# A change to a kernel

A Trainium2 kernel in raw Bass. Each change is traced through the code before it is run; then its result is given, and at the end why.

## The inputs

From the reference program:

~~~python
kernel_name = 'mk_decoder_preln_d2_seqx_r4_9b2c69'
~~~

The reference program's inputs, by name, type and shape:

~~~text
x: float32 [32, 112, 256]
ctx_1024: float32 [32, 375, 256]
L0_attn_Wq: float32 [256, 256]
L0_attn_bq: float32 [256]
L0_attn_Wk: float32 [256, 256]
L0_attn_bk: float32 [256]
L0_attn_Wv: float32 [256, 256]
L0_attn_bv: float32 [256]
L0_attn_Wu: float32 [256, 256]
L0_attn_bu: float32 [256]
L0_attn_Wo: float32 [256, 256]
L0_attn_bo: float32 [256]
L0_attn_scale: float32 [256]
L0_xattn_Wq: float32 [256, 256]
L0_xattn_bq: float32 [256]
L0_xattn_Wk: float32 [256, 256]
L0_xattn_bk: float32 [256]
L0_xattn_Wv: float32 [256, 256]
L0_xattn_bv: float32 [256]
L0_xattn_Wo: float32 [256, 256]
L0_xattn_bo: float32 [256]
L0_ffn_ln1_weight: float32 [256]
L0_ffn_ln1_bias: float32 [256]
L0_ffn_ln2_weight: float32 [256]
L0_ffn_ln2_bias: float32 [256]
L0_ffn_qkv_weight: float32 [512, 256]
L0_ffn_proj_weight: float32 [256, 256]
L0_ffn_router_weight: float32 [256, 8]
L0_ffn_moe_w1: float32 [8, 256, 1024]
L0_ffn_moe_w2: float32 [8, 1024, 256]
L1_attn_w_gate: float32 [512, 256]
L1_attn_w_down: float32 [256, 512]
L1_attn_w_a: float32 [256, 256]
L1_attn_w_i: float32 [256, 256]
L1_attn_w_v: float32 [256, 256]
L1_attn_decay_bias: float32 [256]
L1_attn_g_pre: float32 [256]
L1_attn_g_post: float32 [256]
L1_xattn_Wq: float32 [256, 512]
L1_xattn_Wkv: float32 [256, 1024]
L1_xattn_null_kv: float32 [2, 64]
L1_xattn_ln_q_g: float32 [512]
L1_xattn_ln_q_b: float32 [512]
L1_xattn_ln_out_g: float32 [512]
L1_xattn_ln_out_b: float32 [512]
L1_xattn_Wout: float32 [512, 256]
L1_ffn_weight_int8: int8 [256, 256]
L1_ffn_weight_scale: float32 [256, 1]
L1_ffn_bias: float32 [256]
~~~

## The kernel

This version passes the check below. Parts that the changes do not touch are left out, as marked.

~~~python
from contextlib import ExitStack, contextmanager
import concourse.bass as bass
from concourse import mybir
FP32 = mybir.dt.float32
BF16 = mybir.dt.bfloat16
I32 = mybir.dt.int32
I8 = mybir.dt.int8
ALU = mybir.AluOpType
ACT = mybir.ActivationFunctionType
AX = mybir.AxisListType
P = 128
NB, S, D = 32, 112, 256
T = 375
DC = D // P
TC, TN = 3, 125
TOK = NB * S
NT = TOK // P
NE, CAP, F = 8, 1120, 1024
ROWS = NE * CAP
@contextmanager
def semaphores(nc, prefix):
    made = []
    def sem(name):
        made.append(nc.alloc_semaphore(name=prefix + name))
        return made[-1]
    yield sem
    nc.clear_and_free_semaphores(made)
# ... lines 28 to 34 stand in the diff
            q = p - lag
            kk, pp = k + q // unroll, q % unroll
# ... lines 37 to 42 stand in the diff
        step(s // unroll, s % unroll)
    if last > first:
        with eng.Fori(first, last) as k:
            for p in range(unroll):
                step(k, p)
    for s in range(n, n + most):
        step(s // unroll, s % unroll)
class Chain:
    def __init__(self, eng, sem):
        self.eng, self.sem, self.n = eng, sem, 0
    def begin(self):
        if self.n:
            self.eng.sem_clear(self.sem)
        self.n = 0
    def link(self, ins):
        self.n += 1
        ins.then_inc(self.sem, 1)
        self.eng.wait_ge(self.sem, self.n)
def rsqrt(nc, ch, y, v, t, ti):
    ch.link(nc.vector.tensor_scalar(ti, v.bitcast(I32), 1, None, ALU.logical_shift_right))
    ch.link(nc.vector.tensor_scalar(y.bitcast(I32), ti, -1.0, float(0x5F3759DF), ALU.mult, ALU.add))
    for _ in range(3):
        ch.link(nc.vector.scalar_tensor_tensor(t, y, -0.5, y, ALU.mult, ALU.mult))
        ch.link(nc.vector.tensor_tensor(t, t, v, ALU.mult))
        ch.link(nc.vector.scalar_tensor_tensor(y, t, 1.5, y, ALU.add, ALU.mult))
class Norm:
    def __init__(self, nc, sb, name, n, rows, eps):
        self.nc, self.eps, self.rows = nc, eps, rows
        self.st = sb(f"{name}_st", [n, rows, 6])
        self.mv = sb(f"{name}_mv", [n, rows, 2])
        self.ve = sb(f"{name}_ve", [n, rows])
        self.rs = sb(f"{name}_rs", [n, rows])
        self.t = sb(f"{name}_t", [n, rows])
        self.ti = sb(f"{name}_ti", [n, rows], I32)
    def stats(self, ch, src):
        nc = self.nc
        for r in range(self.rows):
            last = nc.vector.bn_stats(self.st[:, r, :], src(r))
        ch.link(last)
        for r in range(self.rows):
            last = nc.vector.bn_aggr(self.mv[:, r, :], self.st[:, r, :])
        ch.link(last)
        self.finish(ch)
# ... lines 86 to 95 stand in the diff
class TokenRows:
    def __init__(self, nc, sb, name, eps=1e-5, parts=8):
        self.nc, self.parts = nc, parts
# ... lines 99 to 113 stand in the diff
        per = NB // self.parts
# ... lines 115 to 125 stand in the diff
        return self.x[:, b] if isinstance(b, int) else self.x[:, bass.ds(b, 1)].rearrange("s b n -> s (b n)")
    def normed(self, b, out):
        m = self.norm
        mean = m.mv[:, b, 0:1] if isinstance(b, int) else m.mv[:, bass.ds(b, 1), 0]
        scale = m.rs[:, b:b + 1] if isinstance(b, int) else m.rs[:, bass.ds(b, 1)]
        return self.nc.vector.tensor_scalar(out, self.batch(b), mean, scale, ALU.subtract, ALU.mult)
def constants(nc, keep):
# ... lines 133 to 139 left out
    c["before"] = sb("before", [P, P])
    c["first"] = sb("first", [P, NE])
# ... lines 142 to 146 left out
class ConstantsMaker:
    def __init__(self, nc, c, g, made):
        self.nc, self.c, self.g, self.made, self.n = nc, c, g, made, 0
    def link(self, ins):
        self.n += 1
        ins.then_inc(self.made, 1)
        self.g.wait_ge(self.made, self.n)
    def select(self, ap, compare, fill, base, step, length, per_partition):
        self.link(self.nc.gpsimd.affine_select(out=ap, in_=ap, compare_op=compare, fill=fill, base=base,
                                               pattern=[[step, length]], channel_multiplier=per_partition))
# ... lines 157 to 160 left out
    def first(self):
# ... lines 162 to 168 left out
    def others(self):
# ... lines 170 to 173 left out
        self.link(iota(c["first"][:], pattern=[[-1, NE]], base=NE, channel_multiplier=0, allow_small_or_imprecise_dtypes=True))
# ... lines 175 to 181 left out
def linear_attention(nc, rows, x_in, x_out, w, c):
    N2 = 2 * S
    UN = NB // 2
    with ExitStack() as own:
        sb = lambda n, s, d=FP32: own.enter_context(nc.sbuf_tensor("la_" + n, s, d))
        pb = lambda n: own.enter_context(nc.psum_tensor("la_ps_" + n, [P, 512], FP32))
        sem = own.enter_context(semaphores(nc, "la_"))
# ... lines 189 to 192 left out
        scale = sb("scale", [P, DC])
        half_scale = sb("half_scale", [P, DC])
        bvo = {m: sb("bb" + m, [S, 2, D]) for m in "vo"}
        rows.stage(sem, x_in, x_out)
        xn = sb("xn", [S, 2, D])
# ... lines 198 to 220 left out
        xb_done, xn_done, t_done, xnT_done = sem("xb_done"), sem("xn_done"), sem("t_done"), sem("xnT_done")
# ... lines 222 to 224 left out
        e_done = two("e_done")
        em_done = two("em_done")
# ... lines 227 to 233 stand in the diff
        def after(k, p, eng, s, per=1, back=1):
            if isinstance(k, int) and item(k, p) < back:
                return
# ... lines 237 to 243 stand in the diff
                sp.dma_start(bias[m][:], w["b" + m].rearrange("(c p) -> p c", p=P),
                             allow_slow_non_contiguous=True).then_inc(weights, 16)
            sp.dma_start(scale[:], w["scale"].rearrange("(c p) -> p c", p=P),
                             allow_slow_non_contiguous=True).then_inc(weights, 16)
# ... lines 248 to 253 stand in the diff
                sp.dma_start(dst.rearrange("b s n -> s b n"), rows.batch(2 * item(k, p), 2)).then_inc(rows.stored, 16)
            if x_out is not None:
                pipeline(sp, UN, [(store, 2)])
                sp.wait_ge(rows.stored, 16 * UN)
        @block.gpsimd
        def _(g):
            ConstantsMaker(nc, c, g, others_made).others()
            g.wait_ge(weights, 16 * 13)
            def biased(k, p):
                g.wait_ge(xn_done, item(k, p) + 1)
                x = rows.batch(2 * item(k, p), 2)
                nc.gpsimd.tensor_tensor(x, x, bvo["o"][:], ALU.add).then_inc(xb_done, 1)
            pipeline(g, UN, [(biased, 0)])
# ... lines 267 to 277 stand in the diff
            def elu(k, p, dst, e, done, ps, b, elu_done):
                dve.wait_ge(done, item(k, p) + 1)
                ch.link(nc.vector.tensor_scalar(e[:], e[:], 1.0, -1.0, ALU.min, ALU.add))
# ... lines 281 to 284 left out
            def elu_k(k, p):
                ch.begin()
# ... lines 287 to 289 left out
            def elu_q(k, p):
                ch.begin()
# ... lines 292 to 302 left out
            def products(k, p):
# ... lines 304 to 325 left out
            def gate(k, p):
# ... lines 327 to 329 left out
                for i in range(DC):
                    last = nc.vector.scalar_tensor_tensor(gT[:, i], su[:, p, i], half_scale[:, i:i + 1], oT[:, i],
                                                          ALU.mult, ALU.mult)
                last.then_inc(g_done, 1)
            def root(k, p):
                ch.begin()
                if later(k) or p > 0:
                    dve.wait_ge(x2_done[1 - p], k + p)
                dve.wait_ge(ss_done, item(k, p) + 1)
                ch.link(nc.vector.tensor_copy(ss[:], ps_o[0:S, 2 * N2:2 * N2 + 2]))
                rsqrt(nc, ch, rr[:], ss[:], rt[:], rti[:])
# ... lines 341 to 343 left out
            def residual(k, p):
                dve.wait_ge(y_done, item(k, p) + 1)
                dve.wait_ge(ssc_done, item(k, p) + 1)
                dve.wait_ge(xb_done, item(k, p) + 1)
                for b in range(2):
                    x = rows.batch(2 * item(k, p) + b)
# ... lines 350 to 357 stand in the diff
            def transposed(k, p):
                pe.wait_ge(xn_done, item(k, p) + 1)
                after(k, p, pe, xnT_done)
                for i in range(DC):
                    for b in range(2):
                        last = nc.tensor.transpose(ps_t[:, i * N2 + b * S:i * N2 + (b + 1) * S],
                                                   xn[:, b, i * P:(i + 1) * P], c["ident"][0:S, 0:S])
# ... lines 365 to 375 left out
            def values(k, p):
                pe.wait_ge(xnT_done, item(k, p) + 1)
                if not (isinstance(k, int) and item(k, p) == 0):
                    pe.wait_ge(x2_done[1 - p], k + p)
# ... lines 380 to 384 left out
            def energy(b):
                def fn(k, p):
                    pe.wait_ge(eluk_done, item(k, p) + 1)
                    pe.wait_ge(qm_done, item(k, p) + 1)
                    for i in range(DC):
                        if not (isinstance(k, int) and item(k, p) == 0 and b == 0):
                            pe.wait_ge(em_done[i], 2 * item(k, p) + b)
                        nc.tensor.matmul(ps_e[i][0:S, 0:4 * S], kT[:, p, i, b * S:(b + 1) * S],
                                         qm[:, p, i, b].rearrange("p j n -> p (j n)"),
                                         start=True, stop=True).then_inc(e_done[i], 1)
                return fn
            def weighted(b):
                def fn(k, p):
                    pe.wait_ge(vs_done, item(k, p) + 1)
                    after(k, p, pe, oT_done)
                    after(k, p, pe, ssc_done)
                    for i in range(DC):
                        pe.wait_ge(em_done[i], 2 * item(k, p) + b + 1)
                        for j in range(4):
                            last = nc.tensor.matmul(ps_o[32 * j:32 * j + 32, i * N2 + b * S:i * N2 + (b + 1) * S],
                                                    v_s[:, p, b, i * P + 32 * j:i * P + 32 * j + 32], en[:, i, j],
                                                    start=True, stop=True, skip_group_check=True)
                        last.then_inc(r_done, 1)
                return fn
            def output(k, p):
# ... lines 410 to 419 left out
                        last = nc.tensor.matmul(ps_v[0:S, b * D:(b + 1) * D], gT[:, i, b * S:(b + 1) * S],
                                                wt["o"][:, i], start=i == 0, stop=i == DC - 1)
# ... lines 422 to 429 stand in the diff
                act.wait_ge(t_done, item(k, p) + 1)
                after(k, p, act, v_done)
# ... lines 432 to 440 left out
            def gates(k, p):
                act.wait_ge(u_done, item(k, p) + 1)
                after(k, p, act, su_done)
                for i in range(DC):
                    last = nc.scalar.activation(th_u[:, i], ps_u[:, i * N2:(i + 1) * N2], ACT.Tanh,
                                                bias=half_bu[:, i:i + 1], scale=0.5)
# ... lines 447 to 450 left out
            def values(k, p):
                act.wait_ge(vb_done, item(k, p) + 1)
                after(k, p, act, vs_done)
                nc.scalar.activation(th_v[:], v_b[:], ACT.Tanh, scale=0.5).then_inc(tv_done, 1)
            def squares(k, p):
                act.wait_ge(r_done, 4 * item(k, p) + 4)
                after(k, p, act, g_done)
                nc.scalar.activation(oT[:].rearrange("p c n -> p (c n)"), ps_o[:, 0:2 * N2], ACT.Copy).then_inc(oT_done, 1)
                act.wait_ge(oT_done, item(k, p) + 1)
# ... lines 460 to 465 stand in the diff
def cross_attention(nc, rows, x_in, ctx, x_out, w, c):
    H, DH = 16, 16
# ... lines 468 to 471 left out
    with ExitStack() as own:
        sb = lambda n, s, d=FP32: own.enter_context(nc.sbuf_tensor("ca_" + n, s, d))
        sem = own.enter_context(semaphores(nc, "ca_"))
# ... lines 475 to 481 left out
        xn = sb("xn", [S, D])
# ... lines 483 to 489 left out
        rs = sb("rs", [TN, TC, H])
# ... lines 491 to 493 left out
        rows.stage(sem, x_in, x_out)
# ... lines 495 to 499 left out
        xn_done, t_done, xcT_done, kq_done, kT_done, qm_done, v_done, vb_done, qb_done = (
            sem(m) for m in ("xn_done", "t_done", "xcT_done", "kq_done", "kT_done", "qm_done", "v_done", "vb_done", "qb_done"))
# ... lines 502 to 505 left out
        chain = sem("chain")
        def n(k, p):
            return 2 * k + p
        def after(k, p, eng, s):
            if not (isinstance(k, int) and n(k, p) == 0):
                eng.wait_ge(s, n(k, p))
        block = own.enter_context(nc.Block())
        @block.sync
        def _(sp):
            rows.load(sp, x_in)
# ... lines 516 to 522 left out
            def load(k, p):
                if later(k):
                    sp.wait_ge(t_done, n(k, p) - 1)
                sp.dma_start(ct[:, p], ctx[n(k, p)].rearrange("(c t) n -> t c n", c=TC)).then_inc(c_ready[p], 16)
            def store(k, p):
                sp.wait_ge(y_done, n(k, p) + 1)
                sp.dma_start(x_out[n(k, p)], rows.batch(n(k, p))).then_inc(rows.stored, 16)
            pipeline(sp, NB, [(load, 0), (store, 4)])
            sp.wait_ge(rows.stored, 16 * NB)
# ... lines 532 to 540 stand in the diff
            def values(k, p):
                dve.wait_ge(v_done, n(k, p) + 1)
# ... lines 543 to 553 left out
            def shifted(k, p):
                halves = [top(0, i, k, p) for i in range(DC)]
                after(k, p, dve, av_done[0])
                for i, (scores, low) in enumerate(halves):
# ... lines 558 to 566 left out
            def summed(t):
                def fn(k, p):
                    ch.begin()
                    dve.wait_ge(fold_done[t], n(k, p) + 1)
                    after(k, p, dve, vn_done[t])
                    ch.link(nc.vector.tensor_reduce(rs[:, t], folded[:, t], AX.X, ALU.add))
                    nc.vector.reciprocal(rs[:, t], rs[:, t]).then_inc(sum_done[t], 1)
                return fn
            def residual(k, p):
# ... lines 576 to 578 left out
            pipeline(dve, NB, [(residual, 4), (shifted, 2), (summed(2), 3), (tops(1), 2), (summed(0), 2), (norm, 0), (tops(2), 2),
                               (summed(1), 2), (values, 1)])
        @block.tensor
        def _(pe):
            pe.wait_ge(weights, 16 * 8)
            def transposed(k, p):
# ... lines 585 to 591 left out
                pe.wait_ge(xn_done, n(k, p) + 1)
                for i, bank in enumerate((bank_a, bank_b)):
                    last = nc.tensor.transpose(bank[:, T:T + S], xn[:, i * P:(i + 1) * P], c["ident"][0:S, 0:S])
                last.then_inc(t_done, 1)
            def project(k, p):
                pe.wait_ge(xcT_done, n(k, p) + 1)
                for o, bank in enumerate((bank_c, bank_a)):
                    for m, lo, hi in (("k", 0, T), ("q", T, T + S)):
                        for i in range(DC):
                            last = nc.tensor.matmul(bank[:, lo:hi], wt[m][:, i, o * P:(o + 1) * P], xcT[:, i, lo:hi],
# ... lines 602 to 633 left out
            def weighted(t):
                def fn(k, p):
                    if t == 0:
                        after(k, p, pe, y_done)
                    pe.wait_ge(vn_done[t], n(k, p) + 1)
                    for i in range(DC):
                        for j in range(4):
                            for e in range(2):
                                m = 4 * i + j
                                last = nc.tensor.matmul(bank_d[32 * j:32 * j + 32, i * S:(i + 1) * S],
                                                        vm[:, t, m, 32 * e:32 * e + 32],
                                                        es[:, t, (2 * m + e) * S:(2 * m + e + 1) * S],
                                                        start=t == 0 and i == 0 and e == 0, stop=t == TC - 1 and e == 1,
                                                        skip_group_check=True)
                    last.then_inc(av_done[t], 1)
                return fn
            def output(k, p):
# ... lines 651 to 654 left out
            pipeline(pe, NB, [(scores(0), 2), (weighted(0), 3), (transposed, 1), (weighted(1), 3), (scores(1), 2), (project, 1),
                              (weighted(2), 3), (scores(2), 2), (project_v, 1), (output, 3)])
        @block.scalar
        def _(act):
            act.wait_ge(weights, 16 * 8)
            act.wait_ge(bias_scaled, 1)
            def exps(k, p):
# ... lines 662 to 666 left out
            def exps_at(t):
                def fn(k, p):
                    after(k, p, act, av_done[t])
                    for i in range(DC):
                        act.wait_ge(neg_done[i], TC * n(k, p) + t + 1)
                        for h in range(HC):
                            a = HC * i + h
                            last = nc.scalar.activation(es[:, t, a * S:(a + 1) * S], ps_s[0:TN, 2 * i + h // 4, h % 4 * S:(h % 4 + 1) * S],
                                                        ACT.Exp, bias=nm[:, t, a:a + 1])
                        last.then_inc(freed[i], 1)
                return fn
            def copy_a(k, p):
# ... lines 679 to 681 left out
            def copy_t(k, p):
# ... lines 683 to 687 left out
            def copy_kq(k, p):
# ... lines 689 to 691 left out
                for o, bank in enumerate((bank_c, bank_a)):
                    last = nc.scalar.activation(qb[:, o], bank[:, T:T + S], ACT.Identity, bias=bias["q"][:, o:o + 1], scale=DH ** -0.5)
                last.then_inc(qb_done, 1)
                if later(k):
                    act.wait_ge(s_done[1], TC * (n(k, p) - 1))
# ... lines 697 to 703 stand in the diff
            g.wait_ge(vm_zero, 1)
            g.wait_ge(weights, 16 * 8)
            def mask_q(k, p):
# ... lines 707 to 713 left out
            def biased(k, p):
                g.wait_ge(xn_done, n(k, p) + 1)
                nc.gpsimd.tensor_tensor(rows.batch(n(k, p)), rows.batch(n(k, p)), bo[:], ALU.add).then_inc(xb_done, 1)
            def fold(t):
                def fn(k, p):
                    if t == 0:
                        g.wait_ge(exp_done[0], n(k, p) + 1)
                    else:
                        g.wait_ge(freed[1], 2 * n(k, p) + t)
                    after(k, p, g, sum_done[t])
                    heads = es[:, t].rearrange("t (h n) -> t h n", h=H)
                    nc.gpsimd.tensor_tensor(folded[:, t], heads[:, :, 0:HALF], heads[:, :, HALF:S], ALU.add).then_inc(fold_done[t], 1)
                return fn
            def normalized(t):
                def fn(k, p):
                    g.wait_ge(sum_done[t], n(k, p) + 1)
                    g.wait_ge(vb_done, n(k, p) + 1)
                    after(k, p, g, av_done[t])
                    for e in range(2):
                        pair = lambda a: a.rearrange("t (m e n) -> t m e n", e=2, n=DH)[:, :, e]
                        last = nc.gpsimd.tensor_tensor(
                            vm[:, t, :, 48 * e:48 * e + DH], pair(vb[:, p, t]),
                            rs[:, t].rearrange("t (m e) -> t m e", e=2)[:, :, e].unsqueeze(2).to_broadcast([TN, H // 2, DH]),
# ... lines 737 to 743 stand in the diff
    SEQ = P // B
    with ExitStack() as own:
        sb = lambda n, s, d=FP32: own.enter_context(nc.sbuf_tensor("ma_" + n, s, d))
        pb = lambda n: own.enter_context(nc.psum_tensor("ma_ps_" + n, [P, 512], FP32))
        sem = own.enter_context(semaphores(nc, "ma_"))
# ... lines 749 to 755 left out
        xn = sb("xn", [P, 2, D])
# ... lines 757 to 764 left out
        rs = sb("rs", [P, 2, 2 * G])
# ... lines 766 to 785 left out
        hid_done, xn_done, t_done, lnT_done, qk_done, v_done, kb_done, q_done, km_done, vz_done = (
            sem(m) for m in ("hid_done", "xn_done", "t_done", "lnT_done", "qk_done", "v_done", "kb_done", "q_done", "km_done", "vz_done"))
# ... lines 788 to 791 left out
        chain = sem("chain")
# ... lines 793 to 796 left out
        def after(k, p, eng, s, back=1):
            if not (isinstance(k, int) and n(k, p) < back):
                eng.wait_ge(s, n(k, p) - back + 1)
# ... lines 800 to 806 left out
        def _(sp):
            for i in range(7):
                if i:
                    sp.wait_ge(x_loaded, 16 * i)
                sp.dma_start(x[:, 4 * i:4 * i + 4], x_in.rearrange("(p t) n -> p t n", t=NT)[:, 4 * i:4 * i + 4]).then_inc(x_loaded, 16)
# ... lines 812 to 834 left out
        def _(dve):
            V = nc.vector
            ch = Chain(dve, chain)
            def first(k, p):
                ch.begin()
# ... lines 840 to 843 left out
                if p == 3:
                    n1.finish(ch)
                    ch.link(V.tensor_tensor(v2[:], n1.rs[:], n1.rs[:], ALU.mult))
                    ch.link(V.tensor_tensor(v2[:], v2[:], n1.mv[:, :, 1], ALU.mult))
                    ch.link(V.tensor_scalar(v2[:], v2[:], 1e-5, None, ALU.add))
                    rsqrt(nc, ch, rs2[:], v2[:], n1.t[:], n1.ti[:])
            def normed(k, p):
                n1.apply(p, at(hid, k, p), at(x, k, p)).then_inc(hid_done, 1)
            def normed_again(k, p):
                dve.wait_ge(hid_done, n(k, p) + 1)
                after(k, p, dve, t_done, 2)
                V.tensor_scalar(xn[:, p % 2], at(hid, k, p), rs2[:, p:p + 1], None, ALU.mult).then_inc(xn_done, 1)
# ... lines 856 to 869 left out
            def summed(k, p):
                ch.begin()
                dve.wait_ge(exp_done, n(k, p) + 1)
                ch.link(V.tensor_reduce(rs[:, p % 2], es[:, p % 2].rearrange("q (h n) -> q h n", n=SEQ), AX.X, ALU.add))
                V.reciprocal(rs[:, p % 2], rs[:, p % 2]).then_inc(sum_done, 1)
            def residual(k, p):
# ... lines 876 to 879 left out
            def third(k, p):
                ch.begin()
                dve.wait_ge(ha_done, n(k, p) + 1)
                n3.gather(ch, p, ha[:, p])
                if p == 3:
                    n3.finish(ch)
# ... lines 886 to 891 left out
            pipeline(dve, NT, [(mask_v, 6), (routed, 14), (largest, 7), (residual, 10), (shifted, 7), (normed, 4), (third, 10),
                               (normed_again, 4), (first, 0), (summed, 7)], 4)
        @block.tensor
        def _(pe):
# ... lines 896 to 906 left out
            def transposed(k, p):
                pe.wait_ge(xn_done, n(k, p) + 1)
# ... lines 909 to 920 left out
            def weighted(k, p):
                pe.wait_ge(pt_done, n(k, p) + 1)
                pe.wait_ge(vz_done, n(k, p) + 1)
                after(k, p, pe, aT_done)
                for g in range(B):
                    for b in range(2):
                        last = nc.tensor.matmul(ps_o[64 * b:64 * b + 64, 0:2 * P].rearrange("p (r n) -> p r n", r=2)[:, :, SEQ * g:SEQ * (g + 1)],
                                                vz[:, p, g, 64 * b:64 * b + 64], pt[:, p % 2, b, :, SEQ * g:SEQ * (g + 1)],
                                                start=g == 0, stop=g == B - 1, skip_group_check=True)
                last.then_inc(av_done, 1)
# ... lines 931 to 959 left out
            def output(k, p):
# ... lines 961 to 968 left out
        def _(act):
            act.wait_ge(weights, NW)
            def copy_t(k, p):
# ... lines 972 to 984 left out
            def copy_a(k, p):
# ... lines 986 to 996 left out
            def exps(k, p):
                act.wait_ge(sub_done, n(k, p) + 1)
                nc.scalar.activation(es[:, p % 2], es[:, p % 2], ACT.Exp, scale=DH ** -0.5).then_inc(exp_done, 1)
# ... lines 1000 to 1007 left out
        def _(g):
# ... lines 1009 to 1017 left out
            def normalized(k, p):
                g.wait_ge(sum_done, n(k, p) + 1)
                after(k, p, g, p_done, 2)
                nc.gpsimd.tensor_tensor(en[:, p % 2].rearrange("q (h n) -> q h n", n=SEQ), es[:, p % 2].rearrange("q (h n) -> q h n", n=SEQ),
                                        rs[:, p % 2].unsqueeze(2).to_broadcast([P, 2 * G, SEQ]), ALU.mult).then_inc(pn_done, 1)
            pipeline(g, NT, [(mask_k, 6), (base_x, 10), (normalized, 7)], 4)
class ContextKeys:
    H, DH, HD, HC = 8, 64, 512, 4
# ... lines 1026 to 1048 left out
class Beside:
# ... lines 1050 to 1059 left out
    PER = {"A": 2, "K": 4, "V": 3, "E": 3, "C": 1}
    def __init__(self, keys, own, name, wide, first, count, unroll):
        nc = keys.nc
        sem = own.enter_context(semaphores(nc, name))
        self.keys, self.nc, self.wide, self.first, self.count, self.unroll = keys, nc, wide, first, count, unroll
# ... lines 1065 to 1080 left out
    def after(self, k, p, eng, s, per, back=1):
        if not (isinstance(k, int) and self.n(k, p) < back):
            eng.wait_ge(s, per * (self.n(k, p) - back + 1))
# ... lines 1084 to 1090 left out
    def load(self, sp):
        self.keys.load_weights(sp, self.weights)
    def fetch(self, eng):
        def fn(k, p):
            self.after(k, p, eng, self.t_made, 2, 2)
            eng.dma_start(self.keys.ct[:, self.slot(p)], self.keys.ctx[self.batch(k, p)].rearrange("(c t) n -> t c n", c=TC)).then_inc(self.ready[self.slot(p)], 16)
        return fn
    def put(self, eng):
        def fn(k, p):
            eng.wait_ge(self.cx_read, self.n(k, p) + 1)
            eng.dma_start(self.keys.out[self.batch(k, p)], self.keys.cx[:, self.slot(p)]).then_inc(self.stored[self.slot(p)], 16)
# ... lines 1102 to 1106 left out
    def all_stored(self, eng):
        for i in range(2):
            eng.wait_ge(self.stored[i], 16 * ((self.count + 1 - i) // 2))
# ... lines 1110 to 1147 left out
    def exps_t(self, pe, *chunks):
        def fn(k, p):
            K = self.keys
            pe.wait_ge(self.k_read, 4 * self.n(k, p) + 4)
            for t in chunks:
                hi = TN + (t == TC - 1)
# ... lines 1154 to 1158 left out
    def context(self, pe):
        def fn(k, p):
# ... lines 1161 to 1164 left out
            for i in range(K.HC):
                for t in range(TC):
                    hi = TN + (t == TC - 1)
# ... lines 1168 to 1171 left out
    def copy_t(self, act):
# ... lines 1173 to 1179 left out
    def exps(self, act, *chunks):
# ... lines 1181 to 1199 left out
    def copy_e(self, act, *chunks):
        def fn(k, p):
# ... lines 1202 to 1204 left out
            for t in chunks:
                hi = TN + (t == TC - 1)
                act.wait_ge(self.e_made, 3 * self.n(k, p) + t + 1)
                self.nc.scalar.activation(K.eK[0:hi, t], self.bank(p, "E", t)[0:hi, :], ACT.Copy).then_inc(self.e_copied, 1)
# ... lines 1209 to 1233 left out
def dispatch(nc, lg, rows, slots, gates, of_batch, xin, w, w1s, w2s, ternary, keys, count, c):
    with ExitStack() as own:
        sb = lambda n, s, d=FP32: own.enter_context(nc.sbuf_tensor("ro_" + n, s, d))
        sem = own.enter_context(semaphores(nc, "ro_"))
# ... lines 1238 to 1242 left out
        ready, exp_done, tot_done, offs_done, chain, done = (
            sem(m) for m in ("shifted_ready", "exp_done", "tot_done", "offs_done", "chain", "done"))
# ... lines 1245 to 1270 left out
                    nc.tensor.matmul(offs[:], c["before"][:], cum[:, NT - 1], start=True, stop=True).then_inc(offs_done, 1)
# ... lines 1272 to 1305 left out
            ch.link(V.scalar_tensor_tensor(a[:], lg[:], 0.0, each(c["first"]), ALU.is_equal, ALU.mult))
            ch.link(V.tensor_reduce(k1[:], a[:], AX.X, ALU.max))
            ch.link(V.tensor_tensor(one1[:], each(c["first"]), over(k1), ALU.is_equal))
# ... lines 1309 to 1311 left out
            ch.link(V.tensor_tensor(a[:], a[:], each(c["first"]), ALU.mult))
            ch.link(V.tensor_reduce(k2[:], a[:], AX.X, ALU.max))
            ch.link(V.tensor_tensor(one2[:], each(c["first"]), over(k2), ALU.is_equal))
# ... lines 1315 to 1341 left out
def experts(nc, xin, yout, w1, w2, w1s, w2s, ln_w, ln_b, c):
    R2 = 2 * S
    PER = CAP // R2
    FC = F // P
    UN = NE * PER
    with ExitStack() as own:
        sb = lambda n, s, d=FP32: own.enter_context(nc.sbuf_tensor("ex_" + n, s, d))
        pb = lambda n: own.enter_context(nc.psum_tensor("ex_ps_" + n, [P, 512], FP32))
        sem = own.enter_context(semaphores(nc, "ex_"))
# ... lines 1351 to 1365 left out
        rows = lambda a: a[0:ROWS].rearrange("(u b s) n -> u s b n", b=2, s=S)
# ... lines 1367 to 1370 left out
        def after(k, p, eng, s, back=1):
            if not (isinstance(k, int) and n(k, p) < back):
                eng.wait_ge(s, n(k, p) - back + 1)
        block = own.enter_context(nc.Block())
        @block.sync
        def _(sp):
            for t, a in zip(aff, (ln_w, ln_b)):
                sp.dma_start(t[:], a.rearrange("(c p) -> p c", p=P), allow_slow_non_contiguous=True).then_inc(affine, 16)
            def load(k, p):
                if p % PER == 0 and later(k):
                    q = p // PER
                    sp.wait_ge(m2_done, n(k, p) - PER)
                    sp.dma_start(w1s[:, q], w1[2 * k + q].rearrange("(c p) f -> p c f", p=P)).then_inc(w_ready[q], 16)
                    sp.dma_start(w2s[:, q], w2[2 * k + q].rearrange("(c p) n -> p c n", p=P)).then_inc(w_ready[q], 16)
                after(k, p, sp, t_done, 2)
                sp.dma_start(xr[:, p % 2], rows(xin)[n(k, p)]).then_inc(x_ready[p % 2], 16)
# ... lines 1387 to 1390 left out
            for s in y_stored:
                sp.wait_ge(s, 16 * (UN // 2))
# ... lines 1393 to 1425 left out
        def _(act):
            act.wait_ge(affine, 32)
            def copy_t(k, p):
# ... lines 1429 to 1449 left out
def combine(nc, rows, base, slots, gates, yout, x_out, keys, at, count):
    with ExitStack() as own:
        got = own.enter_context(nc.sbuf_tensor("co_rows", [S, 2, NB, D], FP32))
        sem = own.enter_context(semaphores(nc, "co_"))
        rows.stage(sem, base, x_out)
        came = [sem(f"came{i}") for i in range(NB)]
        first, summed, chain = sem("first"), sem("summed"), sem("chain")
# ... lines 1457 to 1460 left out
        def _(sp):
            rows.load(sp, base)
            if x_out is not None:
                sp.wait_ge(summed, NB)
# ... lines 1465 to 1484 left out
        def _(dve):
            V = nc.vector
            ch = Chain(dve, chain)
            stats = rows.norm
            def sums(b):
                dve.wait_ge(rows.loaded[b // (NB // rows.parts)], 16)
                dve.wait_ge(came[b], 32)
                V.scalar_tensor_tensor(rows.x[:, b], got[:, 0, b], gates[:, 0, b:b + 1], rows.x[:, b],
                                       ALU.mult, ALU.add).then_inc(first, 1)
                dve.wait_ge(first, b + 1)
# ... lines 1495 to 1508 left out
        rows.have_stats = True
# ... lines 1510 to 1525 left out
class TernaryWeights:
# ... lines 1527 to 1530 left out
        self.scale = sb("tw_scale", [P, len(self.shape)])
    def stage(self, own, sem):
# ... lines 1533 to 1536 left out
        self.loaded, self.summed, self.totalled, self.chain = (sem(m) for m in ("tw_loaded", "tw_summed", "tw_totalled", "tw_chain"))
    def load(self, sp):
        for m in self.shape:
            sp.dma_start(self.raw[m][:], self.w[m].rearrange("(c p) n -> p c n", p=P)).then_inc(self.loaded, 16)
# ... lines 1541 to 1557 left out
        ch = self.ch
# ... lines 1559 to 1575 left out
        if step in (5, 6, 7):
# ... lines 1577 to 1580 left out
def gated_recurrence(nc, rows, x_in, x_out, w, ternary, keys, first, c):
    UN = NB // 2
# ... lines 1583 to 1586 left out
    with ExitStack() as own:
        sb = lambda n, s, d=FP32: own.enter_context(nc.sbuf_tensor("gr_" + n, s, d))
        pb = lambda n, d=FP32: own.enter_context(nc.psum_tensor("gr_ps_" + n, [P, 2048 // mybir.dt.size(d)], d))
        sem = own.enter_context(semaphores(nc, "gr_"))
# ... lines 1591 to 1594 left out
        rows.stage(sem, x_in, x_out)
# ... lines 1596 to 1650 left out
        chain = sem("chain")
        def n(k, p):
            return 4 * k + p
        def after(k, p, eng, s, back=1):
            if not (isinstance(k, int) and n(k, p) < back):
                eng.wait_ge(m[s], n(k, p) - back + 1)
        def got(k, p, eng, s):
            eng.wait_ge(m[s], n(k, p) + 1)
        side = Beside(keys, own, "gr_ck_", False, first, UN, 4)
        block = own.enter_context(nc.Block())
        row = lambda a: a.rearrange("(a n) -> a n", a=1).to_broadcast([S, D])
        pairs = lambda a: a.rearrange("(u b) s n -> u s b n", b=2)
        @block.sync
        def _(sp):
            rows.load(sp, x_in)
            for t, a in ((decay, "decay_bias"), (g_pre, "g_pre"), (g_post, "g_post")):
                sp.dma_start(t[:], row(w[a])).then_inc(const, 16)
# ... lines 1668 to 1670 left out
        def _(dve):
# ... lines 1672 to 1690 left out
            def d0(k, p):
# ... lines 1692 to 1694 left out
                rows.normed(2 * n(k, p) + 1, xl[:, 1]).then_inc(m["xl_done"], 1)
# ... lines 1696 to 1706 left out
            def integers(src, dst, s_in, s_used, s_out):
                def fn(k, p):
                    got(k, p, dve, s_in)
                    after(k, p, dve, s_used)
                    V.tensor_scalar(dst[:], src[:], -MAGIC, 127.0, ALU.add, ALU.min).then_inc(m[s_out], 1)
# ... lines 1712 to 1789 left out
        def _(pe):
            def reached(k, p, ahead, s):
                pe.wait_ge(m[s], (min(n(k, p) + ahead, UN - 1) if isinstance(k, int) else n(k, p) + ahead) + 1)
# ... lines 1793 to 1874 left out
        def _(act):
# ... lines 1876 to 1904 left out
            def values(k, p):
# ... lines 1906 to 1910 left out
            def decays(k, p):
                got(k, p, act, "za_done")
                after(k, p, act, "ai_done")
                A(eai[:, 0], za[:].rearrange("s b n -> s (b n)"), ACT.Tanh, scale=0.5).then_inc(m["ea_done"], 1)
# ... lines 1915 to 1939 left out
        def _(g):
# ... lines 1941 to 1950 left out
            def normed(k, p):
                got(k, p, g, "xl_done")
                after(k, p, g, "xr_done", 4)
                nc.gpsimd.tensor_tensor(xx[:, p], rows.batch(2 * n(k, p), 2), xl[:], ALU.add).then_inc(m["xx_done"], 1)
# ... lines 1955 to 1960 left out
def linear_cross_attention(nc, rows, context, w, c):
    H, DH, HD = 8, 64, 512
    HC = HD // P
    UN = NB // 2
    N2 = 2 * S
    with ExitStack() as own:
        sb = lambda n, s, d=FP32: own.enter_context(nc.sbuf_tensor("lc_" + n, s, d))
        pb = lambda n: own.enter_context(nc.psum_tensor("lc_ps_" + n, [P, 512], FP32))
        sem = own.enter_context(semaphores(nc, "lc_"))
# ... lines 1970 to 1974 left out
        xn = sb("xn", [S, 2, D])
# ... lines 1976 to 1997 left out
        chain = sem("chain")
        def n(k, p):
            return 2 * k + p
        def after(k, p, eng, s, back=1, per=1):
            if not (isinstance(k, int) and n(k, p) < back):
                eng.wait_ge(s, per * (n(k, p) - back + 1))
        def upto(k, p, ahead):
            return n(k, p) + ahead + 1 if not isinstance(k, int) else min(n(k, p) + ahead, UN - 1) + 1
        def got(k, p, eng, s):
            eng.wait_ge(m[s], n(k, p) + 1)
# ... lines 2008 to 2010 left out
        def _(sp):
# ... lines 2012 to 2018 left out
            def load(k, p):
                after(k, p, sp, m["o_done"], 2)
                for b in range(2):
                    for e in range(2):
                        r = slice(DH * e, DH * (e + 1))
                        sp.dma_start(cx[r, p, b, :, r], context[2 * n(k, p) + b][r]).then_inc(cx_ready[p], 16)
            pipeline(sp, UN, [(load, 2)])
        @block.vector
        def _(dve):
# ... lines 2028 to 2032 left out
            def norm(k, p):
                after(k, p, dve, m["t_done"])
                rows.normed(2 * n(k, p), xn[:, 0])
                rows.normed(2 * n(k, p) + 1, xn[:, 1]).then_inc(m["xn_done"], 1)
# ... lines 2037 to 2056 left out
            def finished(k, p):
                nqo.finish(ch)
                V.scalar_tensor_tensor(shift[:], nqo.mv[:, :, 0], -1.0, nqo.rs[:], ALU.mult, ALU.mult).then_inc(m["shift_done"], 1)
# ... lines 2060 to 2082 left out
            def residual(k, p):
# ... lines 2084 to 2089 left out
        def _(pe):
# ... lines 2091 to 2114 left out
            def output(k, p):
# ... lines 2116 to 2195 left out
def int8_projection(nc, rows, x_in, x_out, w, c):
    UN = NB // 2
    with ExitStack() as own:
        sb = lambda n, s, d=FP32: own.enter_context(nc.sbuf_tensor("ip_" + n, s, d))
        pb = lambda n, d=FP32, k=512: own.enter_context(nc.psum_tensor("ip_ps_" + n, [P, k], d))
        sem = own.enter_context(semaphores(nc, "ip_"))
# ... lines 2202 to 2206 left out
        rows.stage(sem, x_in, x_out)
# ... lines 2208 to 2222 left out
        diag_done, top_done, chain = sem("diag_done"), sem("top_done"), sem("chain")
# ... lines 2224 to 2228 left out
        def item(k, p):
            return 2 * k + p
        @block.sync
        def _(sp):
# ... lines 2233 to 2241 left out
            for p in range(2):
                sp.wait_ge(y_stored[p], 16 * (UN // 2))
# ... lines 2244 to 2276 left out
        def _(act):
            def copy_t(k, p):
# ... lines 2279 to 2284 left out
        def _(dve):
# ... lines 2286 to 2300 left out
            def quantize(k, p):
                ch.begin()
                src = h[:, bass.ds(2 * item(k, p), 2)]
# ... lines 2304 to 2381 left out
~~~

## The check

Each version is built for the chip and then run in the instruction-level simulator with its race detector on. The run must end, and the outputs must be finite and agree with the reference within bounds. A version can fail by a data race, a semaphore race, a deadlock, NaN or inf, wrong values, a read of memory that it has not written, or a refusal by the build. The simulator fills memory that was never written with NaN and refuses most reads of bytes that still belong to an earlier tile.

## Change 1, to the kernel above

~~~diff
--- before.py
+++ after.py
@@ -28,7 +28,7 @@
     nc.all_engine_barrier()
 def later(k):
     return k >= 1 if isinstance(k, int) else True
-def pipeline(eng, n, stages, unroll=2):
+def pipeline(eng, n, stages, unroll=2, loop=True):
     most = max(lag for _, lag in stages)
     def step(k, p):
         for fn, lag in stages:
@@ -37,6 +37,10 @@
             if isinstance(k, int) and not 0 <= unroll * kk + pp < n:
                 continue
             fn(kk, pp)
+    if not loop:
+        for s in range(n + most):
+            step(s // unroll, s % unroll)
+        return
     first = -(-(most + 2) // unroll)
     last = n // unroll
     for s in range(unroll * min(first, last)):
@@ -86,10 +90,19 @@
     def gather(self, ch, r, src):
         ch.link(self.nc.vector.bn_stats(self.st[:, r, :], src))
         ch.link(self.nc.vector.bn_aggr(self.mv[:, r, :], self.st[:, r, :]))
-    def finish(self, ch):
+    def finish(self, ch, lo=0, hi=None):
         nc = self.nc
-        ch.link(nc.vector.tensor_scalar(self.ve[:], self.mv[:, :, 1], self.eps, None, ALU.add))
-        rsqrt(nc, ch, self.rs[:], self.ve[:], self.t[:], self.ti[:])
+        r = slice(lo, hi)
+        ch.link(nc.vector.tensor_scalar(self.ve[:, r], self.mv[:, r, 1], self.eps, None, ALU.add))
+        rsqrt(nc, ch, self.rs[:, r], self.ve[:, r], self.t[:, r], self.ti[:, r])
+    def moments(self, ch, lo, hi, src):
+        nc = self.nc
+        for r in range(lo, hi):
+            last = nc.vector.bn_stats(self.st[:, r, :], src(r))
+        ch.link(last)
+        for r in range(lo, hi):
+            last = nc.vector.bn_aggr(self.mv[:, r, :], self.st[:, r, :])
+        ch.link(last)
     def apply(self, r, out, src):
         return self.nc.vector.tensor_scalar(out, src, self.mv[:, r, 0:1], self.rs[:, r:r + 1],
                                             ALU.subtract, ALU.mult)
@@ -99,15 +112,15 @@
         self.x = sb(name + "_x", [S, NB, D])
         self.norm = Norm(nc, sb, name + "_ln", S, NB, eps)
         self.loaded = self.stored = None
-        self.have_stats = False
+        self.have_stats = self.have_moments = False
     def stage(self, sem, x_in, x_out):
         self.loaded = [sem(f"x_loaded{i}") for i in range(self.parts)] if x_in is not None else None
         self.stored = sem("x_stored") if x_out is not None else None
-    def load(self, eng, x_in):
+    def load(self, eng, x_in, parts=None):
         per = NB // self.parts
         if not self.loaded:
             return
-        for i in range(self.parts):
+        for i in parts or range(self.parts):
             eng.dma_start(self.x[:, i * per:(i + 1) * per],
                           x_in[i * per:(i + 1) * per].rearrange("b s n -> s b n")).then_inc(self.loaded[i], 16)
     def stats(self, eng, ch):
@@ -115,11 +128,19 @@
         if self.have_stats:
             self.have_stats = False
             return
+        if self.have_moments:
+            self.have_moments = False
+            self.norm.finish(ch)
+            return
+        self.stats_of(eng, ch, 0, NB)
+    def stats_of(self, eng, ch, lo, hi):
+        per = NB // self.parts
         def row(b):
             if self.loaded and b % per == 0:
                 eng.wait_ge(self.loaded[b // per], 16)
             return self.x[:, b]
-        self.norm.stats(ch, row)
+        self.norm.moments(ch, lo, hi, row)
+        self.norm.finish(ch, lo, hi)
     def batch(self, b, count=1):
         if count > 1:
             return self.x[:, bass.ds(b, count)]
@@ -227,7 +248,7 @@
         o_done, oT_done, sq_done, g_done, ss_done, ssc_done, y_done, r_done = (
             sem(m) for m in ("o_done", "oT_done", "sq_done", "g_done", "ss_done", "ssc_done", "y_done", "r_done"))
         x2_done = two("x2_done")
-        chain = sem("chain")
+        chain, halves = sem("chain"), sem("halves")
         block = own.enter_context(nc.Block())
         def item(k, p):
             return 2 * k + p
@@ -237,7 +258,7 @@
             eng.wait_ge(s, (item(k, p) - back + 1) * per)
         @block.sync
         def _(sp):
-            rows.load(sp, x_in)
+            rows.load(sp, x_in, [0])
             for m in "qkuvo":
                 sp.dma_start(wt[m][:], w["W" + m].rearrange("(c p) n -> p c n", p=P)).then_inc(weights, 16)
             for m in "qku":
@@ -248,6 +269,7 @@
             for m in "vo":
                 for b in range(2):
                     sp.dma_start(bvo[m][:, b], w["b" + m].rearrange("(a n) -> a n", a=1).to_broadcast([S, D])).then_inc(weights, 16)
+            rows.load(sp, x_in, range(1, rows.parts))
             def store(k, p):
                 sp.wait_ge(x2_done[p], k + 1)
                 dst = x_out[bass.ds(2 * item(k, p), 2)] if not isinstance(k, int) else x_out[2 * item(k, p):2 * item(k, p) + 2]
@@ -267,11 +289,19 @@
         @block.vector
         def _(dve):
             ch = Chain(dve, chain)
-            rows.stats(dve, ch)
+            first = NB // rows.parts
+            rows.stats_of(dve, ch, 0, first)
+            for b in range(2):
+                last = rows.normed(b, xn[:, b])
+            last.then_inc(xn_done, 1)
             dve.wait_ge(weights, 16 * 13)
             ch.link(nc.vector.tensor_scalar(half_bu[:], bias["u"][:], 0.5, None, ALU.mult))
-            ch.link(nc.vector.tensor_scalar(half_scale[:], scale[:], 0.5, None, ALU.mult))
+            nc.vector.tensor_scalar(half_scale[:], scale[:], 0.5, None, ALU.mult).then_inc(halves, 1)
+            dve.wait_ge(halves, 1)
+            rows.stats_of(dve, ch, first, NB)
             def norm(k, p):
+                if item(k, p) == 0:
+                    return
                 after(k, p, dve, t_done)
                 rows.normed(2 * item(k, p), xn[:, 0])
                 rows.normed(2 * item(k, p) + 1, xn[:, 1]).then_inc(xn_done, 1)
@@ -350,8 +380,13 @@
                     last = nc.vector.scalar_tensor_tensor(x, ps_v[0:S, b * D:(b + 1) * D], rr[:, b:b + 1],
                                                           x, ALU.mult, ALU.add)
                 last.then_inc(x2_done[p], 1)
+            def moments(k, p):
+                ch.begin()
+                dve.wait_ge(x2_done[p], k + 1)
+                rows.norm.moments(ch, 2 * item(k, p), 2 * item(k, p) + 2, lambda b: rows.x[:, b])
             pipeline(dve, UN, [(norm, 0), (mask(0), 1), (mask(1), 1), (elu_q, 0), (masked_q, 0), (gate, 1), (root, 1),
-                               (residual, 1), (elu_k, 0), (products, 0)])
+                               (residual, 1), (elu_k, 0), (products, 0), (moments, 2)], loop=False)
+            rows.have_moments = True
         @block.tensor
         def _(pe):
             pe.wait_ge(weights, 16 * 13)
@@ -422,8 +457,8 @@
                 last.then_inc(y_done, 1)
             project_q, project_k, project_u = (project("q", ps_q, eluq_done, q_done), project("k", ps_k, eluk_done, k_done),
                                                project("u", ps_u, ub_done, u_done))
-            pipeline(pe, UN, [(energy(0), 1), (transposed, 0), (weighted(0), 1), (energy(1), 1), (project_q, 0),
-                              (weighted(1), 1), (project_k, 0), (project_u, 0), (output, 1), (values, 0)])
+            pipeline(pe, UN, [(energy(0), 1), (transposed, 0), (energy(1), 1), (weighted(0), 1), (project_q, 0),
+                              (project_k, 0), (weighted(1), 1), (output, 1), (project_u, 0), (values, 0)])
         @block.scalar
         def _(act):
             def copy_t(k, p):
@@ -460,6 +495,7 @@
                 after(k, p, act, ss_done)
                 nc.scalar.activation(sq[:], oT[:], ACT.Square).then_inc(sq_done, 1)
             act.wait_ge(weights, 16 * 13)
+            act.wait_ge(halves, 1)
             exp_q = exp(e_q, ps_q, bias["q"], q_done, eq_done, eluq_done)
             exp_k = exp(e_k, ps_k, bias["k"], k_done, ek_done, eluk_done)
             pipeline(act, UN, [(copy_t, 0), (exp_q, 0), (squares, 1), (exp_k, 0), (gates, 0), (values, 0)])
@@ -532,9 +568,9 @@
         @block.vector
         def _(dve):
             ch = Chain(dve, chain)
+            rows.stats(dve, ch)
             dve.wait_ge(weights, 16 * 8)
             nc.vector.tensor_scalar(bias["q"][:], bias["q"][:], DH ** -0.5, None, ALU.mult).then_inc(bias_scaled, 1)
-            rows.stats(dve, ch)
             def norm(k, p):
                 after(k, p, dve, t_done)
                 rows.normed(n(k, p), xn[:]).then_inc(xn_done, 1)
@@ -697,7 +733,7 @@
                 for o, bank in enumerate((bank_c, bank_a)):
                     last = nc.scalar.activation(kT[:, p, o], bank[:, 0:T], ACT.Identity, bias=bias["k"][:, o:o + 1])
                 last.then_inc(kT_done, 1)
-            pipeline(act, NB, [(exps, 2), (copy_t, 1), (exps_at(1), 2), (copy_kq, 1), (copy_a, 3), (exps_at(2), 2)])
+            pipeline(act, NB, [(copy_t, 1), (exps, 2), (exps_at(1), 2), (copy_kq, 1), (copy_a, 3), (exps_at(2), 2)])
         @block.gpsimd
         def _(g):
             nc.gpsimd.memset(vm[:], 0.0).then_inc(vm_zero, 1)
@@ -737,7 +773,7 @@
                             ALU.mult)
                     last.then_inc(vn_done[t], 1)
                 return fn
-            pipeline(g, NB, [(fold(2), 3), (normalized(2), 3), (fold(0), 2), (normalized(0), 2), (biased, 2), (fold(1), 2), (mask_q, 1),
+            pipeline(g, NB, [(fold(2), 3), (normalized(2), 3), (fold(0), 2), (biased, 2), (fold(1), 2), (mask_q, 1), (normalized(0), 2),
                             (normalized(1), 2)])
 def moe_attention(nc, x_in, base, hid, lg, xin, yout, w, c):
     G, DH, B = 8, 16, 4
~~~

### Trace

1. Hunks in order.
- `pipeline` gains `loop=True`; with False every step has integer k.
- `Norm.finish` takes lo/hi; `moments` is new (`st`, `mv`).
- `TokenRows` gains `have_moments`, `load(parts)` and `stats_of`.
- Linear attention: semaphore `halves`; x part 0 loads before the weights, parts 1 to 7 after them. DVE does statistics and `normed` for rows 0 to 3 and 0 to 1 early; `half_scale` signals `halves`; `norm` skips item 0; `moments` is added at lag 2, unrolled.
- PE order: energy(1) before weighted(0); project_k before weighted(1); output before project_u.
- ACT waits for `halves`.
- Cross attention: statistics precede the weight wait; ACT `copy_t` precedes `exps`; GPSIMD `normalized(0)` follows `mask_q`.

2. `pipeline(loop=False)`: for the linear DVE n = UN = 16 and most = 2, so s runs 0 to 17. At s=0, lag 2 gives q=-2, kk=-1, pp=0, index -2, skipped. At s=17, lag 0 gives 17, skipped, and lag 2 gives 15. Every stage runs for items 0 to 15. Other engines keep Fori with the same item numbers.

3. `load(sp, x_in, [0])`, then `range(1, rows.parts)`: both are truthy, so `parts or range(...)` takes them. With NB=32 and parts=8, part 0 covers rows 0 to 3, and `first` is 4. `stats_of(0, 4)` waits for loaded[0] at b=0. `stats_of(4, 32)` waits for loaded[1] to loaded[7] at b=4, 8, ..., 28. Each x byte is awaited before it is read.

4. `finish(lo, hi)`: `ve[:, r]` and `mv[:, r, 1]` agree in shape, and `rsqrt` receives matching slices. Default lo=0, hi=None covers all rows, as other callers expect. Each instruction goes through `ch.link`, which waits for completion, so the Trainium skill's VectorE warning about a stale same-engine read-after-write is met before `normed` reads `rs`.

5. Is `xn_done` too early? `last.then_inc(xn_done, 1)` follows normed(1), on an in-order engine. Item 0 then returns from `norm`, so the count after item i remains i+1. GPSIMD `biased(0)` may start: it writes x rows 0 and 1 while DVE reads rows 4 to 31. These are disjoint, and rows 0 and 1 have already had linked statistics.

6. `xn_done` no longer implies the weights or `half_bu`. PE, ACT and GPSIMD each have `wait_ge(weights, 16 * 13)`; the DMAs count 5 + 3 + 1 + 4 = 13. ACT `gates` reads `half_bu`: its link finishes before `half_scale` issues, and `act.wait_ge(halves, 1)` follows. `gate` on DVE reads `half_scale` after `dve.wait_ge(halves, 1)`. `halves` has one increment and no clear while in use. The identity had no dependence on `xn_done` through GPSIMD before either. Closed.

7. `moments(k, p)` waits for `x2_done[p]` at k+1. Residual of item 2k+p raises that semaphore to exactly k+1, one step earlier on the same engine, so there is no deadlock. Item 5 (k=2, p=1): x2_done[1] ≥ 3, from items 1, 3 and 5. It overwrites mv rows 10 and 11, last read by `norm` two steps before; that read leads through xn_done, PE and y_done to x2_done. `ch.begin()` clears a chain whose increments have all been awaited. Item 15 covers rows 30 and 31, so all 32 rows get moments.

8. Does `rows.stats` in cross attention find the right flag? Linear attention sets `have_moments`; `stats` then runs `finish` over all rows before any `normed`. A leftover `have_stats` would skip it. The flag is set in `combine`; the layer call order is left out. The printed second recurrent stage suggests a different consumer, but the line is not visible.

9. PE order, linear. Energy(1) of item i waits for `em_done[i]` at 2·item+1, supplied by mask(0), which follows energy(0). No cycle. It overwrites `ps_e` only after that mask has read it. Weighted(0) waits for em_done 2·item+1, and oT_done and ssc_done of the previous item.

10. Is `en` still safe? `en[:, i, j]` has no index for b, so mask(1) overwrites what weighted(0) reads. Formerly energy(1) followed weighted(0) on PE, so e_done also covered that read, since the Trainium skill states that matmuls complete in program order. Now mask(1) needs its own wait on `r_done`. Its body is left out. `r_done` is incremented once per i, four per item, although `squares` needs only `4 * item(k, p) + 4`; that finer count fits a mask wait per half, but does not prove one. The suspicion stays open.

11. project_k before weighted(1): it needs `xnT_done` and the previous item's `eluk_done`, both from earlier work. ACT runs exp_q, squares, exp_k, so squares gets weighted(1) after project_k without a circle. Output(s-1) needs gate(s-1), whose DVE predecessors include masks(s-1) and elu_q(s), all fed by PE entries earlier in the list. Project_u(s) is needed only by gates(s) and products(s), after residual(s-1) on DVE. `values` remains last, so x2_done and the xnT release by v_done keep their meaning.

12. Cross ACT. At step s, copy_t(s-1) needs transposed(s-1), behind scores(0)(s-2) and weighted(0)(s-3). The first needs bank frees by exps_at(2)(s-3), ACT step s-1; the second needs normalized(0)(s-3), GPSIMD step s-1. Neither needs exps(s-2). `norm(s-1)` ran on DVE at step s-1. No cycle in the printed waits; waits at 585 to 591 and 683 to 687 are left out.

13. Cross GPSIMD. normalized(0)(s-2) now follows fold(1) and mask_q. Its consumer weighted(0) has lag 3, the next step. Fold(1) needs exps_at(1)(s-2), fed by tops(1), which precedes summed(0) on DVE; mask_q(s-1) needs copy_kq(s-1), after exps_at(1). None wait on vn_done[0](s-2). `rs[:, 0]` is rewritten only after `vn_done[0]`. Biased still waits for `xn_done`, and residual has lag 4.

14. Moving cross statistics before the weights: `bias_scaled` is later but still raised, and ACT waits for it. No new buffers are added.

15. No certain fault was found. The riskiest visible new access is the early normed write and `biased(0)`, closed by the disjoint rows and by `xn_done`. The open point is `en` under the swapped energy(1) and weighted(0), a possible data race if mask(1) lacks an `r_done` wait; the per-i increment speaks for one. The forecast is a pass, with a data race as the chief alternative.

Verdict before the run: it passes the check (chance of passing: 80 in 100).

### Result

The version passed the check.

## Why change 1 passed

A near version read memory that it had not written, or went out of bounds:

~~~text
RuntimeError: Attempt to read data for sbuf tensor la_half_bu (id: 32) accessed memory that's uninitialized
~~~

From that version to this one (the hunks that bear on the fault; 3 others are left out):

~~~diff
--- before.py
+++ after.py
@@ -249,5 +249,5 @@
             sem(m) for m in ("o_done", "oT_done", "sq_done", "g_done", "ss_done", "ssc_done", "y_done", "r_done"))
         x2_done = two("x2_done")
-        chain = sem("chain")
+        chain, halves = sem("chain"), sem("halves")
         block = own.enter_context(nc.Block())
         def item(k, p):
@@ -295,8 +295,9 @@
                 last = rows.normed(b, xn[:, b])
             last.then_inc(xn_done, 1)
-            rows.stats_of(dve, ch, first, NB)
             dve.wait_ge(weights, 16 * 13)
             ch.link(nc.vector.tensor_scalar(half_bu[:], bias["u"][:], 0.5, None, ALU.mult))
-            ch.link(nc.vector.tensor_scalar(half_scale[:], scale[:], 0.5, None, ALU.mult))
+            nc.vector.tensor_scalar(half_scale[:], scale[:], 0.5, None, ALU.mult).then_inc(halves, 1)
+            dve.wait_ge(halves, 1)
+            rows.stats_of(dve, ch, first, NB)
             def norm(k, p):
                 if item(k, p) == 0:
@@ -495,4 +496,5 @@
                 nc.scalar.activation(sq[:], oT[:], ACT.Square).then_inc(sq_done, 1)
             act.wait_ge(weights, 16 * 13)
+            act.wait_ge(halves, 1)
             exp_q = exp(e_q, ps_q, bias["q"], q_done, eq_done, eluq_done)
             exp_k = exp(e_k, ps_k, bias["k"], k_done, ek_done, eluk_done)
~~~

The easiest break is `half_bu`. Before the change, DVE computed it ahead of `pipeline`, and `norm` raised `xn_done` only afterwards. PE `transposed`, which waits on `xn_done`, and ACT `gates`, further down that path, therefore came after the write.

The change raises `xn_done` for item 0 straight after `rows.normed(b, xn[:, b])`, so that order is gone. `act.wait_ge(weights, 16 * 13)` covers only the loaded weights, not a value that DVE derives from them.

The near version also ran `rows.stats_of(dve, ch, first, NB)`, 28 rows, before writing `half_bu`. Its message names `la_half_bu` as uninitialized. The message does not name the reader; likely it is `gates`, with `bias=half_bu[:, i:i + 1]`.

Here DVE links the `half_bu` write, then raises `halves` on the `half_scale` write. ACT passes `act.wait_ge(halves, 1)` before any activation, and `dve.wait_ge(halves, 1)` protects `gate`. Moving the statistics after these writes shortens ACT's wait; the semaphore gives the order. The rule comes from the code: within this block the engines are ordered only by semaphores, and a wait for a source does not cover a value derived from it.

`biased` on rows 0 and 1 cannot disturb the later statistics, which read rows 4 to 31.

On a chip. No chip run of this version is shown, and a pass in the simulator leaves that open.

The trace in hindsight. The forecast was right. Step 6 decided it: it saw that `xn_done` no longer implies `half_bu`, counted 5 + 3 + 1 + 4 = 13 weight loads, and closed the read with `halves`.

Step 15 ranked the early `normed` write and `biased(0)` as riskiest; the near run points to the read closed in step 6.

The pass settles, in the simulator only, the open doubts of step 8 (flag order) and step 10 (`en` against mask(1)). Steps 8 and 10 said that they rested on left-out lines. Steps 9, 11 and 12 rested partly on left-out mask, products and cross-attention bodies.

To carry over. When a "done" signal is raised earlier to start other engines, list every value the old order also made ready, and check that each derived one, such as a halved bias, is covered by a wait on the engine that reads it.
